# A change to a kernel

A Trainium2 kernel in raw Bass. Each change is traced through the code before it is run; then its result is given, and at the end why.

## The inputs

From the reference program:

~~~python
kernel_name = 'mk_xattn_ffn_d2_seqx_r4_53aaa3'
~~~

The reference program's inputs, by name, type and shape:

~~~text
x: float32 [4, 512, 256]
ctx_1024: float32 [4, 64, 256]
mask_1x1xSxS2_ik1: int32 [1, 1, 512, 64]
L0_xattn_tab_g: float32 [256]
L0_xattn_tab_b: float32 [256]
L0_xattn_vid_g: float32 [256]
L0_xattn_vid_b: float32 [256]
L0_xattn_Wq: float32 [256, 768]
L0_xattn_Wk: float32 [256, 768]
L0_xattn_Wv: float32 [256, 768]
L0_xattn_q_g: float32 [768]
L0_xattn_q_b: float32 [768]
L0_xattn_k_g: float32 [768]
L0_xattn_k_b: float32 [768]
L0_xattn_Wo: float32 [768, 256]
L0_xattn_bo: float32 [256]
L0_ffn_w1_w: float32 [1024, 256]
L0_ffn_w1_s: float32 [1024]
L0_ffn_w2_w: float32 [1024, 256]
L0_ffn_w2_s: float32 [1024]
L0_ffn_h1_w: float32 [1024, 1024]
L0_ffn_h1_s: float32 [1024]
L0_ffn_h2_w: float32 [1024, 1024]
L0_ffn_h2_s: float32 [1024]
L0_ffn_w3_w: float32 [256, 1024]
L0_ffn_w3_s: float32 [256]
L1_xattn_Wq: float32 [256, 256]
L1_xattn_bq: float32 [256]
L1_xattn_Wk: float32 [256, 256]
L1_xattn_bk: float32 [256]
L1_xattn_Wv: float32 [256, 256]
L1_xattn_bv: float32 [256]
L1_xattn_Wo: float32 [256, 256]
L1_xattn_bo: float32 [256]
L1_ffn_gate_w: float32 [256, 8]
L1_ffn_gate_b: float32 [8]
L1_ffn_w1: float32 [8, 256, 1024]
L1_ffn_b1: float32 [8, 1024]
L1_ffn_w2: float32 [8, 1024, 256]
L1_ffn_b2: float32 [8, 256]
~~~

## The kernel

This version passes the check below. Parts that the changes do not touch are left out, as marked.

~~~python
from contextlib import ExitStack
import numpy as np
import concourse.bass as bass
from concourse import mybir
F32 = mybir.dt.float32
F32R = mybir.dt.float32r
BF16 = mybir.dt.bfloat16
I32 = mybir.dt.int32
U32 = mybir.dt.uint32
ALU = mybir.AluOpType
ACT = mybir.ActivationFunctionType
AX = mybir.AxisListType
P = 128
B, S, D = 4, 512, 256
KEYS = 64
ROWS = B * KEYS
TT = S // P
# ... lines 18 to 24 left out
H1, DH1 = 16, 16
G1 = P // DH1
NG1 = H1 // G1
PAIRS1 = H1 // 2
# ... lines 29 to 56 left out
def after(eng, sem, turn, per_turn, n):
    eng.wait_ge(sem, turn * per_turn + (n + 1))
class Order:
# ... lines 60 to 64 left out
    def join(self):
        if self.turn is None:
            self.eng.wait_ge(self.sem, self.n)
        else:
            after(self.eng, self.sem, self.turn, self.per_turn, self.n)
    def step(self, ins):
        self.mark(ins)
        self.join()
    def end(self):
        assert self.n == self.per_turn, (self.n, self.per_turn)
def build(nc, x, ctxt, mask, cols_d, rows_d, const_d, wk0_d, wv0_d, wq0_d, wo0_d, wk1_d, wv1_d, wq1_d, wo1_d,
          fw1_d, fw2_d, fh1_d, fh2_d, fw3_d, gate_w_d, ew1_d, ew2_d, eb2_d, rows_d2, ffn_copy, out):
    top = ExitStack()
    with top:
        base = -(-nc.sbuf_base // 128) * 128
        def at(name, shape, kb, dt=F32):
            return nc.alloc_sbuf_tensor_at(name, shape, dt, offset=base + int(kb * 1024))
# ... lines 82 to 100 left out
        head_sum = at("head_sum", [P, TT, H1], 26.5)
# ... lines 102 to 137 left out
        mask_i = at("mask_i", [P, TT, KEYS], 173.5, I32)
        keep_f = at("keep_f", [P, TT, 2, KEYS], 174.5)
        qb_wide = at("qb_wide", [P, PAIRS, P], 177.5)
        w_mean = at("w_mean", [P, D], 180.5)
        f_ha = [at("f_ha_" + n, [P, KH, S], kb, F32R) for n, kb in (("hi", 125.5), ("lo", 141.5))]
        f_hb = [at("f_hb_" + n, [P, KH, S], kb, F32R) for n, kb in (("hi", 157.5), ("lo", 173.5))]
        f_xT = [at("f_xT_" + n, [P, KD, S], kb, F32R) for n, kb in (("hi", 157.5), ("lo", 161.5))]
# ... lines 145 to 151 stand in the diff
        c_oT = at("c_oT", [P, NG1, S], 150.5)
        k1_blocks = at("k1_blocks", [P, 2, NG1, HALF1, KEYS], 185.5)
        v1_blocks = at("v1_blocks", [P, 2, PAIRS1, 2 * DH1], 154.5)
        shift_in = at("shift_in", [P, NT], 203.625)
        shift_out = at("shift_out", [P, NT], 203.6875)
        ew2 = at("ew2", [P, E, KH, D], 37.5)
# ... lines 158 to 200 left out
        ps = top.enter_context(nc.psum_tensor("ps", [P, 8, 512], F32))
        def con(name, n):
            return const[:, CONST_AT[name]:CONST_AT[name] + n]
# ... lines 204 to 207 left out
        ident = con("ident", P)
# ... lines 209 to 220 left out
        f_tp_full, f_x_hi, f_x_lo, f_mm_full, f_act_out, f_up_taken, f_split, f_y_taken, f_var, f_norm, f_dve = (
# ... lines 222 to 243 left out
        def bit_steps(order, c, weights):
# ... lines 245 to 260 left out
            nc.vector.tensor_reduce(weight_bits_f[:, c:c + 1], bits[:, 0:n], AX.X, ALU.max).then_inc(f_bits_or, 1)
# ... lines 262 to 266 left out
        def take_bits(dve, c, bank):
            dve.wait_ge(f_bits_sum, c + 1)
            nc.vector.tensor_copy(inexact[:, c:c + 1], ps[:, bank, 0:1]).then_inc(f_checked, 1)
        def normalise(pool, dst, batch, done, done_turn, per_turn, first, src=x_res):
# ... lines 271 to 277 left out
            pool.tensor_tensor(dst, dst, wide(rstd_all[:, bass.ts(batch, TT)]), ALU.mult).then_inc(done, 1)
# ... lines 279 to 290 left out
        LAST = B - 1
        UNIT_BANKS = (1, 6, 7)
# ... lines 293 to 296 left out
        ACT_UNITS = VT_UNITS + B * VW_UNITS + 1
# ... lines 298 to 324 left out
        def attn0_gpsimd(pool):
# ... lines 326 to 334 left out
            def query_rstd(b):
# ... lines 336 to 338 left out
                pool.tensor_tensor(q_rstd[:], q_var[:], con("minus_half", TT), ALU.pow).then_inc(a_q_rstd, 1)
# ... lines 340 to 346 left out
            def divide(b, j):
                pool.wait_ge(a_inv, TT * b + j + 1)
                p = a_tok[:, b % 2, j, :].rearrange("p (n k) -> p n k", k=KEYS)
                pool.tensor_tensor(p, p, head_sum[:, j, 0:H0].unsqueeze(2).broadcast_to([P, H0, KEYS]), ALU.mult)\
                    .then_inc(a_prob, 1)
# ... lines 352 to 358 left out
            pool.sem_inc(f_y_taken, TT - 1)
# ... lines 360 to 392 left out
        def attn0_tensor(pe):
            def columns(b):
# ... lines 395 to 415 left out
            def scores(b, j):
                n = b * TT + j
                if n >= 2:
                    pe.wait_ge(a_s_taken, n - 1)
                for h in range(2):
                    for k in range(KD):
                        ins = nc.tensor.matmul(ps[:, 2 + 2 * (j % 2) + h, 0:HALF], a_xT[:, k, j * P:(j + 1) * P],
                                               m_all[:, b, k, h * HALF:(h + 1) * HALF],
                                               start=(k == 0), stop=(k == KD - 1))
                ins.then_inc(a_s_full, 1)
            def probabilities(b, first):
                if first == 0:
                    pe.wait_ge(a_prob, TT * (b + 1))
                    if b < LAST:
                        pe.wait_ge(a_q_var, b + 2)
                for g in range(first, first + 2):
                    if g >= 2 or b == LAST:
                        pe.wait_ge(a_pT_out, b * PAIRS + g - 1)
                    for j in range(TT):
                        ins = nc.tensor.transpose(ps[:, g % 2, j * P:(j + 1) * P],
                                                  a_tok[:, b % 2, j, g * P:(g + 1) * P], ident)
                    ins.then_inc(a_pT_full, 1)
# ... lines 438 to 454 left out
            def value_columns(u):
                bank = unit_bank(u)
# ... lines 457 to 464 left out
            def value_outputs(b, i):
                u = VT_UNITS + b * VW_UNITS + i
                bank = unit_bank(u)
# ... lines 468 to 565 left out
            bank = unit_bank(u)
# ... lines 567 to 572 left out
            for i in range(2):
                bank = unit_bank(u + 1 + i)
# ... lines 575 to 580 left out
            bank = unit_bank(u + 3)
# ... lines 582 to 613 left out
        def attn0_scalar(act):
# ... lines 615 to 622 left out
            def columns(b):
# ... lines 624 to 629 left out
            def exponential(b, j):
                act.wait_ge(a_sub, TT * b + j + 1)
                nc.scalar.activation(a_tok[:, b % 2, j, :], a_tok[:, b % 2, j, :], ACT.Exp).then_inc(a_exp, 1)
            def probabilities(b, first):
                for g in range(first, first + 2):
                    act.wait_ge(a_pT_full, PAIRS * b + g + 1)
                    if g == 0 and b:
                        act.wait_ge(a_o_full, TT * b)
                    nc.scalar.activation(a_pT[:, g, :], ps[:, g % 2, :], ACT.Identity).then_inc(a_pT_out, 1)
# ... lines 639 to 661 left out
            nc.scalar.activation(gram[:].rearrange("p k n -> p (k n)"), ps[:, 3, :], ACT.Identity).then_inc(p_g_out, 1)
# ... lines 663 to 669 left out
            for g in range(PAIRS):
                act.wait_ge(p_m_full, g + 1)
                nc.scalar.activation(m_all[:, :, :, 2 * g * KEYS:(2 * g + 1) * KEYS],
                                     ps[:, M_BANKS[g % 2][0], :].rearrange("p (c b k) -> p b c k", c=KD, b=B),
                                     ACT.Identity).then_inc(p_even, 1)
# ... lines 675 to 712 left out
        def attn0_vector(dve):
            order = Order(dve, p_dve)
            def x_stats(b):
# ... lines 716 to 722 left out
                nc.vector.tensor_scalar(var_eps[:, batch(b)], mean_var[:, batch(b), 1], 1.0 + EPS, EPS * EPS,
                                        ALU.mult, ALU.add).then_inc(a_xvar, 1)
            def products(b):
                for k in range(KD):
# ... lines 727 to 729 left out
                    nc.vector.tensor_tensor(a_sq[:, k, :], ps[:, k, :], a_xT[:, k, :], ALU.mult).then_inc(a_prod, 1)
# ... lines 731 to 736 left out
            def subtract_max(b, j):
# ... lines 738 to 748 left out
                heads = tok.rearrange("p (n k) -> p n k", k=KEYS)
                top_ = head_max[:, j, 0:H0]
# ... lines 751 to 753 left out
            def invert_sum(b, j):
                dve.wait_ge(a_exp, TT * b + j + 1)
                if b:
                    dve.wait_ge(a_prob, TT * (b - 1) + j + 1)
                sums = head_sum[:, j, 0:H0]
                order.step(nc.vector.tensor_reduce(
                    sums, a_tok[:, b % 2, j, :].rearrange("p (n k) -> p n k", k=KEYS), AX.X, ALU.add))
                nc.vector.reciprocal(sums, sums).then_inc(a_inv, 1)
            def residual(b, j):
                n = b * TT + j
                dve.wait_ge(a_o_full, n + 1)
                if j == 0:
                    dve.wait_ge(a_bo, b + 1)
                x_tile = x_res[:, n, :]
                nc.vector.tensor_tensor(x_tile, x_tile, ps[:, 7 - j % 2, 0:D], ALU.add).then_inc(a_o_taken, 1)
                dve.wait_ge(a_o_taken, n + 1)
                moments(order, n, [x_tile])
                add_eps(n).then_inc(a_var, 1)
# ... lines 772 to 779 left out
            for i, name in enumerate(("k_g", "k_b")):
                nc.vector.tensor_tensor(kq_cols[:, i * PAIRS:(i + 1) * PAIRS], cols[:, COLS[name]:COLS[name] + PAIRS],
                                        scaled[:, 0:PAIRS], ALU.mult).then_inc(p_cols, 1)
# ... lines 783 to 786 left out
            nc.vector.tensor_scalar(w_mean[:], ps[:, 3, 0:D], 1.0 / INNER, None, ALU.mult).then_inc(p_mean, 1)
# ... lines 788 to 796 left out
            for g in range(PAIRS):
                dve.wait_ge(p_kn_full, g // 2 + 1)
                dve.wait_ge(p_kq, 2 * (g // 2 + 1))
                nc.vector.tensor_scalar(kT[:, g, :], ps[:, 4 + g // 2, g % 2 * ROWS:(g % 2 + 1) * ROWS],
                                        col("k_g", g), col("k_b", g), ALU.mult, ALU.add).then_inc(p_kT, 1)
# ... lines 802 to 832 left out
            for b in range(B):
                dve.wait_ge(p_unit, ACT_UNITS + 1 + b // 2)
                bank = UNIT_BANKS[(ACT_UNITS + b // 2) % len(UNIT_BANKS)]
# ... lines 836 to 838 left out
            nc.vector.tensor_scalar(fillT[:], ps[:, UNIT_BANKS[(ACT_UNITS + 2) % len(UNIT_BANKS)], :], -1.0, MASKED,
                                    ALU.add, ALU.mult).then_inc(p_mask, 1)
# ... lines 841 to 885 left out
        def ring_free(pe, turn, n):
# ... lines 887 to 890 left out
            elif n < 2 * KH:
                after(pe, *((f_up_taken, turn, KH) if n % 2 else (f_act_out, turn, F_HID)), n // 2 + 1)
            else:
                after(pe, f_act_out, turn, F_HID, KH + n - 2 * KH + 1)
        F_MM = 4 * KH + TT
        RANK_AT, RANK_BANK = 2 * TT * E, (4, 5, 1, 5)
        LATE = 2
        g_act, g_own, g_end, hot_ready, expert_ready, token_ready, bf_ready, rank_full, lo_ready, hi_ready, \
            place_token, place_tile, place_full, weight_hot, weight_full, weight_ready, g_sub = (sem(n) for n in (
# ... lines 900 to 913 stand in the diff
            sp.wait_ge(a_o_full, NT)
            sp.wait_ge(f_bits_or, 1)
            sp.dma_start(fh2[:], ffn_copy[4]).then_inc(ld_h2, 16)
        def ffn_gpsimd(pool):
            for i in range(B):
                after(pool, f_tp_full, i, KD, KD)
# ... lines 920 to 932 left out
        def ffn_tensor(pe):
# ... lines 934 to 943 left out
            def step(one_pass, out, w, x, w_at, x_at, k, swap):
                for part in range(2):
                    wk = w[:, k, w_at].bitcast(F32R) if one_pass else w[:, k, w_at]
                    xk = x[part][:, k, x_at]
                    xk = xk if one_pass else xk.bitcast(F32)
                    ins = nc.tensor.matmul(out, *((xk, wk) if swap else (wk, xk)),
                                           start=(k == 0 and part == 0),
                                           stop=(k == w.shape[1] - 1 and part == 1))
                return ins
# ... lines 953 to 970 left out
            def columns(b):
# ... lines 972 to 982 left out
            first, second = pe.value_load(inexact[0:1, 0:1]), None
            for i in range(B):
# ... lines 985 to 1012 left out
                tokens = [slice(j * P, (j + 1) * P) for j in range(TT)]
# ... lines 1014 to 1036 left out
        def ffn_vector(dve):
            def columns(b):
# ... lines 1039 to 1045 left out
            for i in range(B):
                order = Order(dve, f_dve, i, F_HID + 3 * TT)
                for m in range(F_HID):
                    o = m % KH
                    raw = f_raw[:, m % 3, :]
                    if m < KH:
                        after(dve, f_mm_full, i, F_MM, 2 * o + 2)
                        after(dve, f_act_out, i, F_HID, m + 1)
                        nc.vector.scalar_tensor_tensor(raw, ps[:, ring_bank(2 * o + 1), :], col("w2_s", o), raw,
                                                       ALU.mult, ALU.mult).then_inc(f_up_taken, 1)
# ... lines 1056 to 1069 left out
                for j in range(TT):
                    after(dve, f_mm_full, i, F_MM, 4 * KH + j + 1)
                    x_tile = x_res[:, i * TT + j, :]
                    nc.vector.tensor_tensor(f_tmp[:, j % 2, :], ps[:, ring_bank(4 * KH + j), 0:D], row("s3"), ALU.mult)\
                        .then_inc(f_y_taken, 1)
                    after(dve, f_y_taken, i, TT, TT - 1 + j + 1)
                    if j == 0:
                        after(dve, f_norm, i, 2, 0)
                    order.step(nc.vector.tensor_tensor(x_tile, x_tile, f_tmp[:, j % 2, :], ALU.add))
                    moments(order, j, [x_tile])
                    add_eps(j).then_inc(f_var, 1)
                order.end()
# ... lines 1082 to 1089 stand in the diff
                ins.then_inc(c_x_full, 1)
        def attn1_queries(pe, b):
            pe.wait_ge(c_x_out, KD * (b + 1))
            for o in range(NG1):
                for k in range(KD):
                    ins = nc.tensor.matmul(ps[:, o, :], wq1[:, k, o * P:(o + 1) * P], first_or(c_xT, b)[:, k, :],
                                           start=(k == 0), stop=(k == KD - 1))
                ins.then_inc(c_q_full, 1)
        def attn1_columns_out(act, b):
            for k in range(KD):
                act.wait_ge(c_x_full, KD * b + k + 1)
                nc.scalar.activation(first_or(c_xT, b)[:, k, :], ps[:, k, :], ACT.Identity).then_inc(c_x_out, 1)
        def attn1_queries_out(act, b):
            for o in range(NG1):
                act.wait_ge(c_q_full, NG1 * b + o + 1)
                nc.scalar.activation(first_or(c_qT, b)[:, o, :], ps[:, o, :], ACT.Identity, scale=DH1 ** -0.5,
                                     bias=scaled[:, 2 * PAIRS + o:2 * PAIRS + o + 1]).then_inc(c_q_out, 1)
        def attn1_sync(sp):
            sp.wait_ge(c_s_full, TT)
            sp.dma_start(ew2[:], ew2_d.rearrange("e p k n -> p e k n")).then_inc(ld_ew, 16)
            rows_at = rows_d2.rearrange("(t p) d -> p t d", p=P)
            for b in range(B):
                tiles = slice(b * TT, (b + 1) * TT)
                sp.wait_ge(c_wo_taken, TT * (b + 1))
                sp.dma_start(rows_at[:, tiles, D:2 * D], x_res[:, tiles, :]).then_inc(rows_stored, 16)
                if b < LAST:
                    sp.wait_ge(c_xn, TT * (b + 1))
                else:
                    sp.wait_ge(c_xn_last, TT)
                sp.dma_start(rows_at[:, tiles, 0:D], xn_e[:, tiles, :]).then_inc(rows_stored, 16)
        def attn1_keys(pool, b):
            if b == 0:
                after(pool, f_mm_full, LAST, F_MM, 4 * KH)
            if b >= 2:
                pool.wait_ge(c_s_full, TT * (b - 1))
            for o in range(NG1):
                pool.tensor_tensor(k1_blocks[:, b % 2, o],
                                   k1T[:, o, b * KEYS:(b + 1) * KEYS].unsqueeze(1).broadcast_to([P, HALF1, KEYS]),
                                   con("kmask", HALF1).unsqueeze(2).broadcast_to([P, HALF1, KEYS]), ALU.mult)\
                    .then_inc(c_keys, 1)
        def attn1_gpsimd(pool):
            def values(b):
                if b == 0:
                    after(pool, f_mm_full, LAST, F_MM, F_MM)
                if b >= 2:
                    pool.wait_ge(c_pv_full, NG1 * (b - 1))
                for o in range(NG1):
                    pool.tensor_tensor(v1_blocks[:, b % 2, o * TT:(o + 1) * TT, :],
                                       v1[:, b, o * P:(o + 1) * P].rearrange("p (q c) -> p q c", c=2 * DH1),
                                       con("vmask", 2 * DH1).unsqueeze(1).broadcast_to([P, TT, 2 * DH1]), ALU.mult)\
                        .then_inc(c_values, 1)
            def add_bias(b):
                if b:
                    pool.wait_ge(c_z, TT * b)
# ... lines 1144 to 1154 stand in the diff
                rstd_pow(b * TT, TT).then_inc(c_norm, 1)
                pool.wait_ge(c_norm, b + 1)
                pool.tensor_tensor(shift_out[:, tiles], mean_var[:, tiles, 0], rstd[:, tiles], ALU.mult)\
                    .then_inc(c_shift, 1)
                pool.wait_ge(c_shift, 2 * b + 1)
                pool.tensor_scalar(shift_out[:, tiles], shift_out[:, tiles], -1.0, None, ALU.mult).then_inc(c_shift, 1)
# ... lines 1161 to 1166 stand in the diff
                    for dst, name in ((g_before, "before"), (g_ones, "ones")):
# ... lines 1168 to 1178 stand in the diff
        def attn1_tensor(pe):
            def scores(b, j):
                n = b * TT + j
                if j == 0:
                    pe.wait_ge(c_q_out, NG1 * (b + 1))
                    pe.wait_ge(c_keys, NG1 * (b + 1))
                if n == 0:
                    after(pe, f_act_out, LAST, F_HID, F_HID)
                if n == 1:
                    after(pe, f_y_taken, LAST, TT, TT - 1 + 2)
                if n >= 2:
                    pe.wait_ge(c_sub, n - 1)
                halves = [(ps[:, 2 + 2 * (j % 2) + r, :], slice(r * KEYS, (r + 1) * KEYS)) for r in range(2)]
                for o in range(NG1):
                    for bank, half in halves:
                        nc.tensor.matmul(bank[:, o * D:(o + 1) * D], first_or(c_qT, b)[half, o, j * P:(j + 1) * P],
                                         k1_blocks[half, b % 2, o].rearrange("p g k -> p (g k)"),
                                         start=(o == 0), stop=False)
                for bank, half in halves:
# ... lines 1198 to 1230 stand in the diff
                    ins = nc.tensor.matmul(ps[:, 7 - j % 2, 0:D], c_oT[:, o, j * P:(j + 1) * P], wo1[:, o, :],
                                           start=(o == 0), stop=(o == NG1 - 1))
                ins.then_inc(c_wo_full, 1)
            def gate_columns(b):
                pe.wait_ge(c_xn, TT * (b + 1))
                if b == 0:
                    pe.wait_ge(c_sub, TT * B)
                else:
                    pe.wait_ge(g_out, 2 * b)
                for h in range(2):
# ... lines 1241 to 1245 left out
                    ins.then_inc(g_tp, 1)
            def gate_logits(b):
                pe.wait_ge(g_out, 2 * (b + 1))
                if b >= 2:
                    pe.wait_ge(lo_ready, b - 1)
                for j in range(TT):
                    for k in range(KD):
                        ins = nc.tensor.matmul(ps[:, 4 + b % 2, j * E:(j + 1) * E], g_xT[:, j, k, :], gate_w[:, k, :],
                                               start=(k == 0), stop=(k == KD - 1))
                ins.then_inc(g_mm, 1)
            def ranks_before(b):
                if b == LAST:
                    pe.wait_ge(lo_ready, 2)
                pe.wait_ge(hot_ready, b)
                n = TT if b < LAST else TT + 1
                for t in range(b * TT):
                    nc.tensor.matmul(ps[:, RANK_BANK[b], RANK_AT:RANK_AT + n * E], g_ones[:],
                                     g_hot[:, t, :].unsqueeze(1).broadcast_to([P, n, E]),
                                     start=(t == 0), stop=False)
            def ranks_inside(b):
                pe.wait_ge(hot_ready, b + 1)
                n = TT if b < LAST else TT + 1
# ... lines 1268 to 1274 left out
            def last_gate_columns(j):
                pe.wait_ge(c_xn_last, j + 1)
                if j >= 2:
                    pe.wait_ge(g_out, 2 * LAST + j - 1)
                for k in range(KD):
                    ins = nc.tensor.transpose(ps[:, 2 + j % 2, k * P:(k + 1) * P],
                                              xn_e[:, TT * LAST + j, k * P:(k + 1) * P], ident)
                ins.then_inc(g_tp, 1)
            def last_gate_logits(j):
                pe.wait_ge(g_out, 2 * LAST + j + 1)
                for k in range(KD):
# ... lines 1286 to 1344 stand in the diff
            ranks_before(LAST)
# ... lines 1346 to 1354 stand in the diff
                for j in range(TT):
                    t = b * TT + j
                    nc.scalar.activation(x_in[:, j, :], x_res[:, t, :], ACT.Identity, scale=rstd_all[:, t:t + 1],
                                         bias=shift_in[:, t:t + 1]).then_inc(c_z, 1)
            def rows_out(b, first=0, n=TT):
                act.wait_ge(c_shift, 2 * (b + 1))
# ... lines 1361 to 1376 stand in the diff
                    act.wait_ge(g_tp, 2 * b + h + 1)
                    if b:
                        act.wait_ge(g_mm, b)
# ... lines 1380 to 1416 stand in the diff
                act.wait_ge(g_mm, LAST)
                nc.scalar.activation(g_xT[:, j].rearrange("p k n -> p (k n)"), ps[:, 2 + j % 2, 0:D],
                                     ACT.Identity).then_inc(g_out, 1)
        def choose(order, b):
            tiles = slice(b * TT, (b + 1) * TT)
            e, eq, best, top_ = g_e[:, tiles, :], g_eq[:, tiles, :], g_max[:, tiles], g_top[:, tiles]
            order.eng.wait_ge(g_logits, b + 1)
            order.step(nc.vector.tensor_reduce(best, e, AX.X, ALU.max))
            order.step(nc.vector.tensor_tensor(eq, e, best.unsqueeze(2).broadcast_to([P, TT, E]), ALU.is_equal))
            order.step(nc.vector.tensor_tensor(eq, eq, con("down", E).unsqueeze(1).broadcast_to([P, TT, E]), ALU.mult))
            order.step(nc.vector.tensor_reduce(top_, eq, AX.X, ALU.max))
            nc.vector.tensor_tensor(g_hot[:, tiles, :], eq, top_.unsqueeze(2).broadcast_to([P, TT, E]), ALU.is_equal)\
                .then_inc(hot_ready, 1)
# ... lines 1430 to 1438 left out
        def spread_ranks(b):
            tiles = slice(b * TT, (b + 1) * TT)
            nc.vector.tensor_tensor(g_lo_hot[:, tiles, :], g_lo[:, tiles].unsqueeze(2).broadcast_to([P, TT, P]),
                                    con("count", P).unsqueeze(1).broadcast_to([P, TT, P]), ALU.is_equal)\
                .then_inc(lo_ready, 1)
        def attn1_vector(dve):
            s_order = Order(dve, c_s_own)
# ... lines 1446 to 1465 stand in the diff
                if j == 0:
                    dve.wait_ge(c_bo, b + 1)
                x_tile = x_res[:, n, :]
                nc.vector.tensor_tensor(x_tile, x_tile, ps[:, 7 - j % 2, 0:D], ALU.add).then_inc(c_wo_taken, 1)
                dve.wait_ge(c_wo_taken, n + 1)
                moments(r_order, n, [x_tile])
                add_eps(n).then_inc(c_var, 1)
            def last_rows_out(j):
                t = TT * LAST + j
                dve.wait_ge(c_norm, B - 1 + j + 1)
                center_scale(xn_e[:, t, :], x_res[:, t, :], t).then_inc(c_xn_last, 1)
            def gate_logits(b):
                bank = 4 + b % 2 if b < LAST else 0
                dve.wait_ge(g_mm, b + 1 if b < LAST else LAST + TT)
                nc.vector.tensor_tensor(
                    g_e[:, b * TT:(b + 1) * TT, :], ps[:, bank, 0:TT * E].rearrange("p (t e) -> p t e", e=E),
                    row("gate_b", E).unsqueeze(1).broadcast_to([P, TT, E]), ALU.add).then_inc(g_logits, 1)
            g_order = Order(dve, g_own)
            def rank(b):
# ... lines 1485 to 1536 stand in the diff
        def moe_sync(sp):
            sp.wait_ge(expert_ready, 1)
            for t in range(MT):
                u = t % TURN
                e = sp.value_load(expert[0:1, t:t + 1], min_val=0, max_val=E - 1)
                if t == 1:
# ... lines 1543 to 1550 left out
                sp.dma_start(eb2[:, u, :], eb2_d[bass.ts(e, 1), :].broadcast_to([P, D])).then_inc(e_b2[u], 16)
# ... lines 1552 to 1576 left out
        def moe_tensor(pe):
            def columns(t):
# ... lines 1579 to 1637 left out
        def moe_scalar(act):
# ... lines 1639 to 1642 left out
            nc.scalar.activation(g_ex[:], g_ex[:], ACT.Exp).then_inc(g_act, 1)
# ... lines 1644 to 1656 left out
        def moe_vector(dve):
# ... lines 1658 to 1696 left out
            nc.vector.tensor_scalar(token_in[:], g_who[:], -1.0, 0.0, ALU.add, ALU.max).then_inc(token_ready, 1)
            order.step(nc.vector.tensor_scalar(g_none[:], g_who[:], 0.5, NOBODY, ALU.is_lt, ALU.mult))
            order.step(nc.vector.tensor_tensor(g_who[:], g_none[:], g_who[:], ALU.add))
            nc.vector.tensor_scalar(token[:], g_who[:], -1.0, None, ALU.add).then_inc(token_ready, 1)
# ... lines 1701 to 1711 left out
            def columns(t):
# ... lines 1713 to 1718 left out
            nc.vector.tensor_tensor(weight[:], weight[:], g_weights[:, 0, :], ALU.add).then_inc(weight_ready, 1)
# ... lines 1720 to 1722 left out
            for t in range(MT):
# ... lines 1724 to 1734 left out
                nc.vector.scalar_tensor_tensor(ys[:, u, :], ys[:, u, :], weight[:, t:t + 1], xs[:, u, D:2 * D],
                                               ALU.mult, ALU.add).then_inc(e_y_out, 1)
# ... lines 1737 to 1823 left out
~~~

## The check

Each version is built for the chip and then run in the instruction-level simulator with its race detector on. The run must end, and the outputs must be finite and agree with the reference within bounds. A version can fail by a data race, a semaphore race, a deadlock, NaN or inf, wrong values, a read of memory that it has not written, or a refusal by the build. The simulator fills memory that was never written with NaN and refuses most reads of bytes that still belong to an earlier tile.

## Change 1, to the kernel above

~~~diff
--- before.py
+++ after.py
@@ -145,7 +145,8 @@
         f_raw = at("f_raw", [P, 3, S], 189.5)
         any_bits = [at(f"any_bits{c}", [P, BITS], kb, I32) for c, kb in ((0, 93.5), (1, 173.5))]
         f_tmp = at("f_tmp", [P, 2, D], 195.5)
-        c_tok = [at(f"c_tok{i}", [P, TT, H1, KEYS], kb) for i, kb in enumerate((157.5, 101.5))]
+        c_tok = at("c_tok", [P, TT, H1, KEYS], 157.5)
+        c_sums = at("c_sums", [P, NG1, S], 113.5)
         c_pT = at("c_pT", [P, PAIRS1, S], 117.5)
         c_xT = [at(f"c_xT{i}", [P, KD, S], kb) for i, kb in enumerate((37.5, 173.5))]
         c_qT = [at(f"c_qT{i}", [P, NG1, S], kb) for i, kb in enumerate((41.5, 177.5, 181.5))]
@@ -900,14 +901,13 @@
                 "g_act", "g_own", "g_end", "hot_ready", "expert_ready", "token_ready", "bf_ready", "rank_full",
                 "lo_ready", "hi_ready", "place_token", "place_tile", "place_full", "weight_hot", "weight_full",
                 "weight_ready", "g_sub"))
-        c_z, c_x_full, c_x_out, c_q_full, c_q_out, c_s_full, c_sub, c_exp, c_inv, c_prob, c_pT_full, c_pT_even, c_pT_odd, \
-            c_pv_full, c_pv_out, c_wo_full, c_wo_taken, c_keys, c_values, c_bo, c_var, c_norm, c_shift, c_xn, c_s_own, \
+        c_z, c_x_full, c_x_out, c_q_full, c_q_out, c_s_full, c_sub, c_pT_full, c_pT_out, c_pv_full, c_pv_out, c_inv, \
+            c_heads, c_half, c_wo_full, c_wo_taken, c_keys, c_values, c_bo, c_var, c_norm, c_shift, c_xn, c_s_own, \
             c_r_own, g_tp, g_out, g_mm, g_logits, c_xn_last = (sem(n) for n in (
-                "c_z", "c_x_full", "c_x_out", "c_q_full", "c_q_out", "c_s_full", "c_sub", "c_exp", "c_inv", "c_prob",
-                "c_pT_full", "c_pT_even", "c_pT_odd", "c_pv_full", "c_pv_out", "c_wo_full", "c_wo_taken", "c_keys",
-                "c_values", "c_bo", "c_var", "c_norm", "c_shift", "c_xn", "c_s_own", "c_r_own", "g_tp", "g_out", "g_mm",
-                "g_logits", "c_xn_last"))
-        PAIR_EVEN = PAIRS1 // 2
+                "c_z", "c_x_full", "c_x_out", "c_q_full", "c_q_out", "c_s_full", "c_sub", "c_pT_full", "c_pT_out",
+                "c_pv_full", "c_pv_out", "c_inv", "c_heads", "c_half", "c_wo_full", "c_wo_taken", "c_keys", "c_values",
+                "c_bo", "c_var", "c_norm", "c_shift", "c_xn", "c_s_own", "c_r_own", "g_tp", "g_out", "g_mm", "g_logits",
+                "c_xn_last"))
         def first_or(buffers, b):
             return buffers[0] if b == 0 else buffers[1 + b % (len(buffers) - 1)]
         def ffn_sync(sp):
@@ -1082,8 +1082,8 @@
         def attn1_columns(pe, b):
             if b:
                 pe.wait_ge(c_z, TT * b)
-            if b >= 3:
-                pe.wait_ge(c_pv_out, NG1 * (b - 2))
+            if b >= 2:
+                pe.wait_ge(c_pv_out, NG1 * (b - 1))
             for k in range(KD):
                 for j in range(TT):
                     ins = nc.tensor.transpose(ps[:, k, j * P:(j + 1) * P], x_in[:, j, k * P:(k + 1) * P], ident)
@@ -1144,11 +1144,11 @@
                 tiles = x_res[:, b * TT:(b + 1) * TT, :]
                 pool.tensor_tensor(tiles, tiles, row("bo1").unsqueeze(1).broadcast_to([P, TT, D]), ALU.add)\
                     .then_inc(c_bo, 1)
-            def divide(b, j):
-                pool.wait_ge(c_inv, TT * b + j + 1)
-                p = c_tok[b % 2][:, j]
-                pool.tensor_tensor(p, p, head_sum[:, j, :].unsqueeze(2).broadcast_to([P, H1, KEYS]), ALU.mult)\
-                    .then_inc(c_prob, 1)
+            def scale_heads(b):
+                for o in range(NG1):
+                    pool.wait_ge(c_pv_out, NG1 * b + o + 1)
+                    pool.wait_ge(c_inv, NG1 * b + o + 1)
+                    pool.tensor_tensor(c_oT[:, o, :], c_oT[:, o, :], c_sums[:, o, :], ALU.mult).then_inc(c_heads, 1)
             def rows_scale(b):
                 tiles = slice(b * TT, (b + 1) * TT)
                 pool.wait_ge(c_var, TT * (b + 1))
@@ -1161,6 +1161,8 @@
             for b in range(B):
                 if 1 <= b < LAST:
                     attn1_keys(pool, b + 1)
+                if b >= 1:
+                    scale_heads(b - 1)
                 add_bias(b)
                 values(b)
                 if b == 0:
@@ -1168,11 +1170,8 @@
                         pool.tensor_copy(dst[:], con(name, P)).then_inc(bf_ready, 1)
                     for first in (g_first_i, *g_first):
                         pool.memset(first[:, 0:E], 0.0).then_inc(bf_ready, 1)
-                for j in range(TT):
-                    divide(b, j)
-                if b >= 2:
-                    rows_scale(b - 2)
-            rows_scale(B - 2)
+                if b >= 1:
+                    rows_scale(b - 1)
             for j in range(TT):
                 pool.wait_ge(c_var, TT * LAST + j + 1)
                 rstd_pow(TT * LAST + j).then_inc(c_norm, 1)
@@ -1198,33 +1197,57 @@
                     ins = nc.tensor.matmul(bank, fillT[half, j * P:(j + 1) * P],
                                            each_key[half].rearrange("p g k -> p (g k)"), start=False, stop=True)
                 ins.then_inc(c_s_full, 1)
-            def probabilities(b, first, n):
-                if first == 0:
-                    pe.wait_ge(c_prob, TT * (b + 1))
-                    if b + 2 < B:
-                        pe.wait_ge(c_q_out, NG1 * (b + 3))
-                for m in range(first, first + n):
-                    if m >= 2:
-                        pe.wait_ge(c_pT_odd if m % 2 else c_pT_even, b * PAIR_EVEN + m // 2)
-                    for j in range(TT):
-                        ins = nc.tensor.transpose(ps[:, m % 2, j * P:(j + 1) * P],
-                                                  c_tok[b % 2][:, j, 2 * m:2 * m + 2, :].rearrange("p a k -> p (a k)"),
-                                                  ident)
+            def probabilities(b, j):
+                n = b * TT + j
+                pe.wait_ge(c_sub, n + 1)
+                if j == 0:
+                    if b < LAST:
+                        pe.wait_ge(c_q_out, NG1 * (b + 2))
+                    else:
+                        pe.wait_ge(c_pv_out, NG1 * b)
+                for h in range(2):
+                    if j:
+                        pe.wait_ge(c_pT_out, 2 * (n - 1) + h + 1)
+                    for m in range(TT):
+                        heads = c_tok[:, j, 8 * h + 2 * m:8 * h + 2 * m + 2, :].rearrange("p a k -> p (a k)")
+                        ins = nc.tensor.transpose(ps[:, h, m * P:(m + 1) * P], heads, ident)
                     ins.then_inc(c_pT_full, 1)
+            def heads_and_sums(b, o, columns, heads_out, sums_out):
+                for q in range(TT):
+                    m = q // 2 * TT + 2 * o + q % 2
+                    rows_ = slice(q * 2 * DH1, (q + 1) * 2 * DH1)
+                    nc.tensor.matmul(heads_out[rows_], v1_blocks[:, b % 2, o * TT + q, :], c_pT[:, m, columns],
+                                     start=True, stop=True)
+                for q in range(TT):
+                    m = q // 2 * TT + 2 * o + q % 2
+                    rows_ = slice(q * 2 * DH1, (q + 1) * 2 * DH1)
+                    ins = nc.tensor.matmul(sums_out[rows_], con("vmask", 2 * DH1), c_pT[:, m, columns],
+                                           start=True, stop=True)
+                return ins
             def heads(b):
                 pe.wait_ge(c_values, NG1 * (b + 1))
-                pe.wait_ge(c_pT_even, PAIR_EVEN * (b + 1))
-                pe.wait_ge(c_pT_odd, PAIR_EVEN * (b + 1))
+                pe.wait_ge(c_pT_out, 2 * TT * (b + 1))
+                if b:
+                    pe.wait_ge(c_wo_taken, TT * b)
+                else:
+                    after(pe, f_y_taken, LAST, TT, TT - 1 + TT)
                 for o in range(NG1):
-                    for q in range(TT):
-                        ins = nc.tensor.matmul(ps[q * 2 * DH1:(q + 1) * 2 * DH1, o, :],
-                                               v1_blocks[:, b % 2, o * TT + q, :],
-                                               c_pT[:, q // 2 * TT + 2 * o + q % 2, :], start=True, stop=True)
-                    ins.then_inc(c_pv_full, 1)
+                    heads_and_sums(b, o, slice(0, S), ps[:, o, :], ps[:, 6 + o, :]).then_inc(c_pv_full, 1)
+            def last_heads(hf):
+                if hf == 0:
+                    pe.wait_ge(c_values, NG1 * B)
+                    pe.wait_ge(c_sub, TT * LAST + 3)
+                pe.wait_ge(c_pT_out, 2 * TT * LAST + 4 * (hf + 1))
+                for o in range(NG1):
+                    bank = (2 if hf == 0 else 0) + o
+                    ins = heads_and_sums(LAST, o, slice(hf * D, (hf + 1) * D), ps[:, bank, 0:D], ps[:, bank, D:2 * D])
+                ins.then_inc(c_pv_full, 1)
             def project(b, j):
                 n = b * TT + j
-                if j == 0:
-                    pe.wait_ge(c_pv_out, NG1 * (b + 1))
+                if b < LAST:
+                    pe.wait_ge(c_heads, NG1 * (b + 1))
+                else:
+                    pe.wait_ge(c_half, j // 2 + 1)
                 if n >= 2:
                     pe.wait_ge(c_wo_taken, n - 1)
                 for o in range(NG1):
@@ -1286,59 +1309,61 @@
                     ins = nc.tensor.matmul(ps[:, 0, j * E:(j + 1) * E], g_xT[:, j, k, :], gate_w[:, k, :],
                                            start=(k == 0), stop=(k == KD - 1))
                 ins.then_inc(g_mm, 1)
-            for b in range(B):
+            for b in range(LAST):
                 scores(b, 0)
+                if b:
+                    heads(b - 1)
                 scores(b, 1)
-                if b < LAST:
-                    attn1_columns(pe, b + 1)
-                if b >= 2:
-                    project(b - 2, 0)
-                    project(b - 2, 1)
-                if b < LAST:
-                    attn1_queries(pe, b + 1)
+                attn1_columns(pe, b + 1)
+                attn1_queries(pe, b + 1)
                 scores(b, 2)
-                if b >= 1:
-                    probabilities(b - 1, 0, 2)
+                if b:
+                    project(b - 1, 0)
+                    project(b - 1, 1)
                 scores(b, 3)
-                if b >= 1:
-                    probabilities(b - 1, 2, 2)
-                if b >= 2:
-                    project(b - 2, 2)
-                if b >= 1:
-                    probabilities(b - 1, 4, 2)
-                if b >= 2:
-                    project(b - 2, 3)
-                if b >= 1:
-                    probabilities(b - 1, 6, 2)
-                    heads(b - 1)
-            project(B - 2, 0)
-            project(B - 2, 1)
+                probabilities(b, 0)
+                probabilities(b, 1)
+                if b:
+                    project(b - 1, 2)
+                probabilities(b, 2)
+                if b:
+                    project(b - 1, 3)
+                probabilities(b, 3)
+            scores(LAST, 0)
+            heads(LAST - 1)
+            scores(LAST, 1)
+            scores(LAST, 2)
+            probabilities(LAST, 0)
+            project(LAST - 1, 0)
+            probabilities(LAST, 1)
+            project(LAST - 1, 1)
+            scores(LAST, 3)
+            last_heads(0)
+            project(LAST - 1, 2)
+            probabilities(LAST, 2)
+            project(LAST - 1, 3)
+            probabilities(LAST, 3)
+            project(LAST, 0)
+            project(LAST, 1)
             gate_columns(0)
-            project(B - 2, 2)
-            project(B - 2, 3)
+            last_heads(1)
             gate_logits(0)
-            probabilities(LAST, 0, 4)
             gate_columns(1)
-            probabilities(LAST, 4, 2)
-            gate_logits(1)
-            probabilities(LAST, 6, 2)
             pe.wait_ge(bf_ready, 5)
             ranks_inside(0)
-            heads(LAST)
-            project(LAST, 0)
-            project(LAST, 1)
-            gate_columns(2)
             project(LAST, 2)
             project(LAST, 3)
+            gate_logits(1)
+            gate_columns(2)
             ranks_before(1)
             ranks_inside(1)
             gate_logits(2)
             last_gate_columns(0)
             last_gate_columns(1)
             last_gate_logits(0)
-            ranks_before(2)
             last_gate_columns(2)
             last_gate_logits(1)
+            ranks_before(2)
             ranks_inside(2)
             last_gate_columns(3)
             last_gate_logits(2)
@@ -1346,9 +1371,6 @@
             last_gate_logits(3)
             ranks_inside(LAST)
         def attn1_scalar(act):
-            def exponential(b, j):
-                act.wait_ge(c_sub, TT * b + j + 1)
-                nc.scalar.activation(c_tok[b % 2][:, j], c_tok[b % 2][:, j], ACT.Exp).then_inc(c_exp, 1)
             def rows_in(b):
                 act.wait_ge(shift_ready, b + 1)
                 act.wait_ge(c_x_full, KD * b)
@@ -1361,16 +1383,18 @@
                 for t in range(b * TT + first, b * TT + first + n):
                     nc.scalar.activation(xn_e[:, t, :], x_res[:, t, :], ACT.Identity, scale=rstd[:, t:t + 1],
                                          bias=shift_out[:, t:t + 1]).then_inc(c_xn, 1)
-            def probabilities(b, first, n):
-                for m in range(first, first + n):
-                    act.wait_ge(c_pT_full, PAIRS1 * b + m + 1)
-                    if m == 0 and b:
+            def exponentials(b, j):
+                for h in range(2):
+                    act.wait_ge(c_pT_full, 2 * (b * TT + j) + h + 1)
+                    if j == 0 and b:
                         act.wait_ge(c_pv_full, NG1 * b)
-                    nc.scalar.activation(c_pT[:, m, :], ps[:, m % 2, :], ACT.Identity)\
-                        .then_inc(c_pT_odd if m % 2 else c_pT_even, 1)
+                    nc.scalar.activation(c_pT[:, h * TT:(h + 1) * TT, j * P:(j + 1) * P],
+                                         ps[:, h, :].rearrange("p (m n) -> p m n", m=TT), ACT.Exp).then_inc(c_pT_out, 1)
             def heads(b):
                 for o in range(NG1):
                     act.wait_ge(c_pv_full, NG1 * b + o + 1)
+                    if b and o == 0:
+                        act.wait_ge(c_wo_full, TT * b)
                     nc.scalar.activation(c_oT[:, o, :], ps[:, o, :], ACT.Identity).then_inc(c_pv_out, 1)
             def gate_columns(b):
                 for h in range(2):
@@ -1380,37 +1404,27 @@
                     nc.scalar.activation(g_xT[:, 2 * h:2 * h + 2].rearrange("p j k n -> p (j k n)"),
                                          ps[:, 2 + h, :], ACT.Identity).then_inc(g_out, 1)
             rows_in(1)
-            for b in range(B):
-                if b < LAST:
-                    attn1_columns_out(act, b + 1)
-                exponential(b, 0)
-                exponential(b, 1)
-                if b < LAST:
-                    attn1_queries_out(act, b + 1)
+            for b in range(LAST):
+                if b:
+                    heads(b - 1)
+                attn1_columns_out(act, b + 1)
+                attn1_queries_out(act, b + 1)
                 if b + 2 < B:
                     rows_in(b + 2)
-                if b == LAST:
-                    rows_out(0)
-                if b >= 1:
-                    probabilities(b - 1, 0, 2)
-                exponential(b, 2)
-                if b >= 1:
-                    probabilities(b - 1, 2, 4)
-                exponential(b, 3)
-                if b >= 1:
-                    probabilities(b - 1, 6, 2)
-                    heads(b - 1)
+                for j in range(TT):
+                    exponentials(b, j)
+                    if b == LAST - 1 and j == 2:
+                        rows_out(0)
+            heads(LAST - 1)
+            exponentials(LAST, 0)
+            exponentials(LAST, 1)
+            exponentials(LAST, 2)
+            rows_out(1, 0, 2)
+            exponentials(LAST, 3)
+            rows_out(1, 2, 2)
             gate_columns(0)
-            probabilities(LAST, 0, 1)
-            rows_out(1, 0, 2)
-            probabilities(LAST, 2, 1)
-            rows_out(1, 2, 2)
             gate_columns(1)
-            probabilities(LAST, 4, 1)
-            probabilities(LAST, 6, 1)
-            rows_out(2, 0, 2)
-            heads(LAST)
-            rows_out(2, 2, 2)
+            rows_out(2)
             gate_columns(2)
             for j in range(TT):
                 act.wait_ge(g_tp, 2 * LAST + j + 1)
@@ -1446,20 +1460,29 @@
             r_order = Order(dve, c_r_own)
             def subtract_max(b, j):
                 dve.wait_ge(c_s_full, TT * b + j + 1)
-                if b >= 2:
-                    dve.wait_ge(c_pT_full, PAIRS1 * (b - 1))
+                if b:
+                    dve.wait_ge(c_pT_full, 2 * (TT * (b - 1) + j + 1))
                 logits = ps[:, 2 + 2 * (j % 2):4 + 2 * (j % 2), :].rearrange("p o (g k) -> p (o g) k", k=KEYS)
                 top_ = head_max[:, j, :]
                 s_order.step(nc.vector.tensor_reduce(top_, logits, AX.X, ALU.max))
-                nc.vector.tensor_tensor(c_tok[b % 2][:, j], logits, top_.unsqueeze(2).broadcast_to([P, H1, KEYS]),
+                nc.vector.tensor_tensor(c_tok[:, j], logits, top_.unsqueeze(2).broadcast_to([P, H1, KEYS]),
                                         ALU.subtract).then_inc(c_sub, 1)
-            def invert_sum(b, j):
-                dve.wait_ge(c_exp, TT * b + j + 1)
-                if b:
-                    dve.wait_ge(c_prob, TT * (b - 1) + j + 1)
-                sums = head_sum[:, j, :]
-                s_order.step(nc.vector.tensor_reduce(sums, c_tok[b % 2][:, j], AX.X, ALU.add))
-                nc.vector.reciprocal(sums, sums).then_inc(c_inv, 1)
+            def invert_sums(b):
+                for o in range(NG1):
+                    dve.wait_ge(c_pv_full, NG1 * b + o + 1)
+                    if b:
+                        dve.wait_ge(c_heads, NG1 * (b - 1) + o + 1)
+                    nc.vector.reciprocal(c_sums[:, o, :], ps[:, 6 + o, :]).then_inc(c_inv, 1)
+            def last_heads(hf):
+                dve.wait_ge(c_pv_full, NG1 * LAST + hf + 1)
+                dve.wait_ge(c_heads, NG1 * LAST)
+                dve.wait_ge(c_wo_full, TT * (LAST - 1) + 2 * (hf + 1))
+                tokens = slice(hf * D, (hf + 1) * D)
+                for o in range(NG1):
+                    bank = (2 if hf == 0 else 0) + o
+                    s_order.step(nc.vector.reciprocal(c_sums[:, o, tokens], ps[:, bank, D:2 * D]))
+                    ins = nc.vector.tensor_tensor(c_oT[:, o, tokens], ps[:, bank, 0:D], c_sums[:, o, tokens], ALU.mult)
+                ins.then_inc(c_half, 1)
             def residual(b, j):
                 n = b * TT + j
                 dve.wait_ge(c_wo_full, n + 1)
@@ -1485,52 +1508,45 @@
                 dve.wait_ge(rank_full, b + 1)
                 token_rank(g_order, b)
                 spread_ranks(b)
-            def last_probabilities(m):
-                dve.wait_ge(c_pT_full, PAIRS1 * LAST + m + 1)
-                dve.wait_ge(c_pv_full, NG1 * LAST)
-                nc.vector.tensor_copy(c_pT[:, m, :], ps[:, m % 2, :]).then_inc(c_pT_odd, 1)
-            for b in range(B):
+            for b in range(LAST):
                 subtract_max(b, 0)
+                if b:
+                    invert_sums(b - 1)
                 subtract_max(b, 1)
-                if b >= 2:
-                    residual(b - 2, 0)
-                invert_sum(b, 0)
                 subtract_max(b, 2)
-                if b >= 2:
-                    residual(b - 2, 1)
-                invert_sum(b, 1)
+                if b:
+                    residual(b - 1, 0)
                 subtract_max(b, 3)
-                invert_sum(b, 2)
-                if 2 <= b < LAST:
-                    residual(b - 2, 2)
-                invert_sum(b, 3)
-                if b == LAST:
-                    residual(b - 2, 2)
-                if b >= 2:
-                    residual(b - 2, 3)
-            residual(B - 2, 0)
-            residual(B - 2, 1)
-            residual(B - 2, 2)
-            last_probabilities(1)
-            residual(B - 2, 3)
-            gate_logits(0)
-            last_probabilities(3)
-            choose(g_order, 0)
-            last_probabilities(5)
-            gate_logits(1)
-            last_probabilities(7)
-            choose(g_order, 1)
-            rank(0)
+                if b:
+                    residual(b - 1, 1)
+                    residual(b - 1, 2)
+                    residual(b - 1, 3)
+            subtract_max(LAST, 0)
+            invert_sums(LAST - 1)
+            subtract_max(LAST, 1)
+            subtract_max(LAST, 2)
+            residual(LAST - 1, 0)
+            subtract_max(LAST, 3)
+            residual(LAST - 1, 1)
+            last_heads(0)
+            residual(LAST - 1, 2)
+            residual(LAST - 1, 3)
             residual(LAST, 0)
             residual(LAST, 1)
+            last_heads(1)
+            gate_logits(0)
+            choose(g_order, 0)
             last_rows_out(0)
+            last_rows_out(1)
             residual(LAST, 2)
-            last_rows_out(1)
             residual(LAST, 3)
             last_rows_out(2)
+            rank(0)
+            gate_logits(1)
+            last_rows_out(3)
+            choose(g_order, 1)
+            gate_logits(2)
             rank(1)
-            gate_logits(2)
-            last_rows_out(3)
             choose(g_order, 2)
             rank(2)
             gate_logits(LAST)
~~~

### Trace

1. Hunks in order.
- Allocation: one `c_tok` at 157.5, new `c_sums` at 113.5.
- Semaphores: c_exp, c_prob, c_pT_even/odd go; c_pT_out, c_heads, c_half come.
- `attn1_columns`: the c_pv_out wait moves to b>=2.
- Pool: `divide` becomes `scale_heads`; `rows_scale` shifts by one batch.
- PE: new `probabilities` (banks 0,1), `heads_and_sums`, `heads` (banks 0,1,6,7), `last_heads` (banks 2,3 then 0,1), `project` waits, new issue order.
- Scalar: Exp moves to PSUM evacuation; `heads` gains a c_wo_full wait.
- Vector: `invert_sums`, `last_heads`, new order of residual, gate and rank work.

2. Space. c_tok is 4·16·64·4 = 16 KiB, 157.5 to 173.5. c_sums is 2·512·4 = 4 KiB, 113.5 to 117.5, ending where c_pT begins. It lies within the old second c_tok (101.5 to 117.5). Its first write follows c_pv_full 1, and `heads(0)` waits for the last f_y_taken. Tenants of this range in unseen lines cannot be listed.

3. Is the arithmetic still a softmax? `exponentials` applies Exp to the transposed shifted logits and writes c_pT[:, 4h+m, j·128..]; the heads are 8h+2m and 8h+2m+1, so pair index 4h+m means the same heads as before. v1_blocks is v1 times vmask, and vmask as stationary sums the 64 keys of each head into its 16 rows. The reciprocal then scales c_oT rows. The values agree provided vmask holds ones, which its use as a mask implies.

4. Accumulation bits. Each q writes 32 rows with start and stop. In `last_heads` the sums share a bank with the heads, and their start clears bits, not data, as the Trainium skill's PSUM page says. The head products are finished single matmuls, so nothing is lost.

5. The f_y_taken count in `heads(0)`: `after(..., LAST, TT, TT-1+TT)` gives 12+7+1 = 20. The passing vector code waits i·4+j+5 after its own increment; for i=3, j=3 that is also 20. The count is reachable.

6. c_tok reuse. `subtract_max(1,0)` waits c_pT_full 2, exactly the two transposes of (0,0); (3,3) waits 2·12 = 24. Banks 0,1: `probabilities(0,0)` waits c_q_out 4; (n=1,h=0) waits c_pT_out 1; (3,0) waits c_pv_out 6. `heads(0)` waits c_pT_out 8. `attn1_columns(2)` waits c_pv_out 2. Each previous reader is covered.

7. c_pT reuse: Scalar waits c_pv_full 2b at j=0, after both groups of `heads(b-1)`. v1_blocks: `values(2)` waits c_pv_full 2. Both hold.

8. Banks 6,7. `heads(1)` waits c_wo_taken 4. `project(b)` waits c_heads 2(b+1), behind c_inv, so the sums have been read. c_sums is overwritten only after c_heads 2(b-1)+o+1. Scalar's c_oT write waits c_wo_full 4b.

9. `last_heads`. hf=0 on PE uses banks 2,3 after c_sub 15, the read of `scores(3,2)`; c_pT_out 28 covers columns 0 to 255. hf=1 uses banks 0,1 after 32. Vector waits c_pv_full 7 and 8, c_heads 6, c_wo_full 10 and 12, matching `project(2,1)` and `project(2,3)`. The reciprocal is joined by `s_order.step` before use, and the multiply has one PSUM input only. `gate_columns(0)` reuses banks 2,3 after `project(LAST,0)` has waited c_half 1.

10. Is there a cycle? In loop 1, PE runs scores(1,0), heads(0), scores 1, columns, queries, scores 2, project 0 and 1, scores 3; Vector runs subtract 0, invert, subtract 1 and 2, residual 0, subtract 3. None waits on a later item. Pool's `scale_heads(0)` needs c_pv_out 2 and c_inv 2, both early. At the end, `project(2,0)` needs c_heads 6, from Pool after `rows_scale(1)` (c_var 8, reached in loop 2). `ranks_inside(0)` needs hot_ready 1, from `choose(0)`, before any residual that needs `project(LAST,2)`. `last_rows_out` 0 to 3 need c_norm 4 to 7, each after its own c_var. No cycle appears.

11. Gate banks under the new order. Logits(b) use bank 4+b%2; ranks use RANK_BANK (4,5,1,5) at column RANK_AT = 2·TT·E. Bank 4: `ranks_inside(0)` waits hot_ready 1, after Vector's `gate_logits(0)` read through `choose(0)`. `gate_logits(2)` waits lo_ready 1, after rank(0). Those are ordered.

12. Bank 5: what orders PE's `ranks_before(1)` after Vector's `gate_logits(1)` read? PE now issues `gate_logits(1)`, `gate_columns(2)`, `ranks_before(1)`. The waits are c_xn 12, g_out 4 and hot_ready 1. c_xn 12 comes from Scalar's `rows_out(2)`, behind c_shift 6 and c_var 12, the residuals of batch 2. g_out 4 comes from Scalar's `gate_columns(1)`. hot_ready 1 comes from `choose(0)`. Vector reaches `gate_logits(1)` only after residual(LAST,3), last_rows_out(2) and rank(0), so none of the three counts covers it. PE first awaits hot_ready 2 in `ranks_inside(1)`, after the four matmuls of `ranks_before(1)`.

13. Did the old code order this pair? Vector ran `gate_logits(1)` and then `last_probabilities(7)`, which raised c_pT_odd; PE's `heads(LAST)` waited for c_pT_odd 16, before `ranks_before(1)`. The change removed that incidental link.

14. Does disjoint data save it? Vector reads columns 0 to TT·E; the ranks write from 2·TT·E, all 128 partitions of the same bank. The Trainium skill's PSUM page says a TensorE write and a VectorE read on one bank and quadrant collide even at disjoint columns. The check counts unordered bank conflicts as races. The kernel's own lo_ready wait in `gate_logits(2)` likewise guards disjoint columns of bank 4.

15. Other late pairs: `ranks_before(2)` uses bank 1, free since c_half 2; `last_gate_logits` uses bank 0 after the same; `ranks_before(LAST)` waits lo_ready 2. These are ordered.

16. Weighing: spaces, counts, arithmetic and progress hold. The one fault is PE writing bank 5 in `ranks_before(1)` with no order against Vector's read in `gate_logits(1)`. In time the writes may well finish first, so values would stay right. A detector that works by bank and by ordering should report it. The forecast is a race on PSUM bank 5, with some doubt over whether disjoint columns are reported.

Verdict before the run: it fails with a data race (chance of passing: 29 in 100).

### Result

The version failed with a data race.

~~~text
PsumBankConflict: PSUM bank conflict (core 0): DVE READ(ps) and the earlier PE WRITE(ps) both use PSUM bank 5, partitions 0-31, and nothing orders them: the earlier instruction is PE instruction #2496 and engine DVE is only synchronized with PE instructions through #2484.
Prior Instruction I-6335 :  PE Matmult out=[dt.float32@ps_set+2624:[[4096, 128], [1, 32]]] in=[dt.bfloat16@g_hot_179_set+24:[[128, 128], [0, 4], [1, 8]], dt.bfloat16@g_ones_146_set:[[128, 128], [1, 128]]] start_tensor_calc=False stop_tensor_calc=False tile_size=(128, 128) tile_position=(0, 0) 
Current Instruction I-11110 : DVE TensorTensor wait:S[g_mm]>=2 out=[dt.float32@g_e_174_set+32:[[128, 128], [1, 32]]] in=[dt.float32@ps_set+2560:[[4096, 128], [1, 32]], dt.float32@rows_61_set+1024:[[1032, 128], [0, 4], [1, 8]]] op=AluOpType.add  update:S[g_logits]++1
~~~

## Trying a fix

Step 12 found this: bank 5, PE #2496 writing at 2624 in `ranks_before(1)`, DVE reading at 2560 after `g_mm` 2, synchronized only through #2484. `ranks_before(1)` needs `g_logits` 2, the read's own increment; a general `hot_ready` `b + 1` would deadlock `ranks_before(LAST)`.

~~~diff
--- before.py
+++ after.py
@@ -1280,4 +1280,6 @@
                 if b == LAST:
                     pe.wait_ge(lo_ready, 2)
+                if b == 1:
+                    pe.wait_ge(g_logits, 2)
                 pe.wait_ge(hot_ready, b)
                 n = TT if b < LAST else TT + 1
~~~

The read of bank 5 raises `g_logits` to 2, so the rank matmuls now follow it. Vector reaches that read needing only `g_mm` 2, `c_norm` 6 and the earlier ranks, all issued before the new wait, so no cycle appears. The third increment needs `g_mm` 3, raised by PE after the wait, so the count is safe. Bank 1 and the last use of bank 5 are already ordered. The remaining risk is a second fault in left-out lines. Chance of passing: 85 in 100.

The patched version passed the check.

The run confirms the cure: the four rank matmuls now follow the bank-5 read, and no second fault appeared. The patched version was not run on a chip. The order is only what is needed: `ranks_inside(1)` already waited for `hot_ready` 2, which follows the read, so only the four matmuls of `ranks_before(1)` are newly held behind it. The list of what Vector needs before the read left out `c_wo_full` 16, for `residual(LAST, 3)`; PE raises it in `project(LAST, 3)`, also before the new wait. The forecast's doubt about left-out lines did not materialize.

## Why change 1 failed

The deciding rule, from the Trainium skill's PSUM page and borne out by the message, is that ordering goes by bank and quadrant, not by column. Before the change, `last_probabilities(7)` and the `c_pT_odd` wait in `heads(LAST)` carried that order. So did the `c_wo_taken` waits for 13 and 14 in `project(LAST, 2)` and `project(LAST, 3)`, because Vector then ran `gate_logits(1)` before `residual(LAST, 0)`. The change removed the first link and broke the second by moving the read behind `residual(LAST, 3)`. By that page a chip would be harmed whenever the accesses overlap: an error status and, mostly, wrong read data (not run).

The trace in hindsight. The forecast was right. Steps 12 to 14 decided it, and they hold: the counts that fail to cover the read, the lost chain, and disjoint columns as no excuse. Step 13 missed the second lost chain, through `c_wo_taken`.

Step 2 left other tenants of the `c_sums` range open, and step 3 assumed that `vmask` holds ones. The patched version passes with both unchanged, which settles them for the check. The doubt in step 16 over disjoint columns is settled by the message, which reports columns 64 to 95 against 0 to 31.

To carry over. When a reordering removes a block whose semaphore also carried the news that an earlier instruction on the same engine had read a PSUM bank, or moves that read behind the instructions whose semaphores carried the news, look for another wait that covers the read before the next TensorE write to the same bank and quadrant, even at other columns.
